# A change to a kernel

A Trainium2 kernel in raw Bass. Each change is traced through the code before it is run; then its result is given, and at the end why.

## The inputs

From the reference program:

~~~python
kernel_name = 'mk_conv_attn_hybrid_d4_conv_nchw128_r4_25f6aa'
~~~

The reference program's inputs, by name, type and shape:

~~~text
x: float32 [16, 32, 16, 16]
L0_conv_w_theta: float32 [4, 32]
L0_conv_w_phi: float32 [4, 32]
L0_conv_w_g: float32 [16, 32]
L0_conv_w_o: float32 [32, 16]
L0_conv_gamma: float32 [1]
L1_conv_gamma: float32 [32]
L1_conv_beta: float32 [32]
L1_conv_W_in: float32 [128, 32]
L1_conv_conv_w: float32 [64, 1, 4]
L1_conv_conv_b: float32 [64]
L1_conv_W_x: float32 [34, 64]
L1_conv_W_dt: float32 [64, 2]
L1_conv_b_dt: float32 [64]
L1_conv_A_log: float32 [64, 16]
L1_conv_D_skip: float32 [64]
L1_conv_W_out: float32 [32, 64]
L1_conv_W_p: float32 [32, 32]
L1_conv_b_p: float32 [32]
L1_conv_s1: float32 [1]
L1_conv_s2: float32 [1]
L2_attn_Wq: float32 [256, 32]
L2_attn_Wk: float32 [256, 32]
L2_attn_Wv: float32 [256, 32]
L2_attn_Wu: float32 [32, 256]
L2_attn_bu: float32 [32]
L2_ffn_router_w: float32 [32, 8]
L2_ffn_router_b: float32 [8]
L2_ffn_expert_w: float32 [8, 32, 32]
L2_ffn_expert_b: float32 [8, 32]
L3_attn_edge_index: int32 [2, 1048576]
L3_attn_edge_values: float32 [1048576]
L3_attn_positions: float32 [65536, 3]
L3_attn_qkv_w: float32 [32, 96]
L3_attn_qkv_b: float32 [96]
L3_attn_proj_w: float32 [32, 32]
L3_attn_proj_b: float32 [32]
L3_attn_gate_w: float32 [4, 1]
L3_attn_gate_b: float32 [4]
L3_ffn_ffn_w1: float32 [33, 19, 32, 128]
L3_ffn_ffn_b1: float32 [33, 19, 128]
L3_ffn_ffn_w2: float32 [33, 19, 128, 32]
L3_ffn_ffn_b2: float32 [33, 19, 32]
L3_ffn_wq: float32 [33, 19, 32, 32]
L3_ffn_wk: float32 [33, 19, 32, 32]
L3_ffn_wv: float32 [33, 19, 32, 32]
L3_ffn_wo: float32 [33, 19, 32, 32]
L3_ffn_attn_mask: bool [33, 19]
L3_ffn_ffn_mask: bool [33, 19]
~~~

## The kernel

This version passes the check below. Parts that the changes do not touch are left out, as marked.

~~~python
from contextlib import ExitStack
import concourse.bass as bass
from concourse import mybir
ALU = mybir.AluOpType
ACT = mybir.ActivationFunctionType
F32 = mybir.dt.float32
BF16 = mybir.dt.bfloat16
I32 = mybir.dt.int32
U32 = mybir.dt.uint32
U8 = mybir.dt.uint8
AX_X = mybir.AxisListType.X
P = 128
C = 32
G = P // C
J = 4
N = 256
NT = J * N
HALF = 512
# ... lines 19 to 21 left out
def hybrid_kernel(nc, a, out):
    with ExitStack() as ctx:
        def sb(name, shape, dt=F32):
            return ctx.enter_context(nc.sbuf_tensor(name, shape, dt))
        def sem(name):
            return ctx.enter_context(nc.semaphore(name))
        ps = ctx.enter_context(nc.psum_tensor("ps", [P, 8, HALF], F32))
        def bank(k, n=1):
            return ps[:, k:k + n, :].rearrange("p a b -> p (a b)")
        ident = sb("ident", [P, P])
# ... lines 32 to 38 left out
        X = sb("X", [P, NT])
        xn = sb("xn", [P, NT])
        sq = sb("sq", [P, NT])
        rstd = sb("rstd", [P, NT])
# ... lines 43 to 64 left out
        S = 16
        PARTS = 3
        BC = PARTS * 2 * S
        w_rows = sb("w_rows", [P, 2, PARTS, 2, S])
        pick_state = sb("pick_state", [BC, S, 2, 64], BF16)
        less_1 = sb("less_1", [BC, 1])
        less_2 = sb("less_2", [BC, 1])
        skip_diag = sb("skip_diag", [P, P])
        late = sb("late", [P, 32 * P])
        parts = late[0:BC, :].bitcast(BF16).rearrange("p (k t) -> p k t", k=2)
        wout_nat = sb("wout_nat", [P, C])
        wout_t = sb("wout_t", [P, C])
        work = sb("work", [P, 23 * NT])
        def area(at, n):
            return work[:, at * NT:(at + n) * NT]
        theta = area(0, 1)
        pool_w = area(1, 1)
        phi_bd = area(2, 1).rearrange("p (j g m) -> p j g m", j=J, g=G)
        gp_bd = area(3, 1).rearrange("p (j g m) -> p j g m", j=J, g=G)
        att = area(4, 2)
        att_t = area(6, 2)
        vb = area(8, 1)
        mx0 = sb("mx0", [P, 32])
        sm0 = sb("sm0", [P, 32])
        rs0 = sb("rs0", [P, 32])
        xi_pad = work[:, 0:16 * 259].rearrange("p (b t) -> p b t", b=B)
        u_act = area(5, 4)
        z_act = area(9, 4)
# ... lines 93 to 99 stand in the diff
        dBu = sb("dBu", [P, 2, NT])
        hst = sb("hst", [P, 2, NT])
        h_buf = [hst[:, 0, :], hst[:, 1, :], area(22, 1)]
        hC = sb("hC", [P, 2, NT])
        b_sb = sb("b_sb", [P, 2, NT])
        bn6 = sb("bn6", [P, J, 6])
        bn2 = sb("bn2", [P, J, 2])
        rs4 = sb("rs4", [P, J])
        H2 = 8
        WT = N // C
        wq2 = sb("wq2", [C, H2, C])
        wk2 = sb("wk2", [C, H2, C])
# ... lines 112 to 124 left out
        vm_buf = [area(12, 1)[:, k * HALF:(k + 1) * HALF] for k in range(2)]
# ... lines 126 to 135 left out
        TT = 2 * J
        lg = area(16, 1)[:, 0 * N:1 * N].rearrange("p (t e) -> p t e", e=E2)
        sel_a = area(16, 1)[:, 1 * N:2 * N].rearrange("p (t e) -> p t e", e=E2)
        sel_b = area(16, 1)[:, 2 * N:3 * N].rearrange("p (t e) -> p t e", e=E2)
        gate = area(16, 1)[:, 3 * N:4 * N].rearrange("p (t e) -> p t e", e=E2)
        top1 = sb("top1", [P, TT * G])
        top2 = sb("top2", [P, TT * G])
        mix = [area(14 + k, 1) for k in range(2)]
        EDGES = a["L3_attn_edge_values"].shape[0]
        EF = EDGES // P
        EC = NT
        NCH = EF // EC
# ... lines 148 to 154 stand in the diff
        SYMBOL = 6
        SPACE = SYMBOL + 1
        PLANES = 4
        e_row = dA[:, :, :].bitcast(I32)
        e_col = dBu[:, :, :].bitcast(I32)
        e_x = hst[:, 0, :].bitcast(I32)
        e_u = hst[:, 1, :]
        e_key = hC[:, 0, :]
        cand = hC[:, 1, 0:SEG]
        k_a = hC[:, 1, SEG:2 * SEG].bitcast(I32)
        k_b = hC[:, 1, 2 * SEG:3 * SEG].bitcast(I32)
        k_key = hC[:, 1, 3 * SEG:4 * SEG].bitcast(I32)
# ... lines 167 to 179 left out
        weight = sb("weight", [P, 1], I32)
# ... lines 181 to 183 left out
        row_hot = [halves(t[:, :, :]).rearrange("p (s r) -> p s r", r=N) for t in (dA, dBu)]
# ... lines 185 to 187 left out
        planes = area(22, 1).rearrange("p (g r) -> p g r", g=G)
        inv_i = hC[:, 1, 0:G * 2 * C].rearrange("p (g c) -> p g c", g=G).bitcast(I32)
        symbols = hC[:, 1, G * 2 * C:G * 2 * C * PLANES].rearrange("p (g k c) -> p g k c", g=G, c=2 * C)
        g_row = dBu[:, 0, 0:GW].bitcast(I32)
        g_col = dBu[:, 1, 0:GW].bitcast(I32)
# ... lines 193 to 220 left out
        k3 = work[:, 6 * NT:6 * NT + J * BL * G * KN].rearrange("p (s g k) -> p s g k", g=G, k=KN)
        q3 = area(2, 4).rearrange("p (s h q) -> p s h q", h=H3, q=C)
        flat2 = lambda t: t[:, :, :].rearrange("p a b -> p (a b)")
        v3 = [flat2(dA), flat2(dBu)]
        vm3 = [flat2(hst), flat2(hC)]
        s3 = [work[:, (14 + 2 * k) * NT:(14 + 2 * k) * NT + G * BL * KN] for k in range(2)]
# ... lines 227 to 242 left out
        p4 = area(8, 1)[:, 0:HALF]
        pt4 = area(9, 1)[:, 0:HALF]
        y4 = area(10, 1)
        w4 = area(11, 1)[:, 0:4 * C].rearrange("p (k c) -> p k c", c=C)
        w1_4 = area(11, 1)[:, HALF:HALF + F]
        w2_4 = area(11, 1)[:, HALF + F:HALF + F + C]
        b1_4 = area(11, 1)[:, HALF + F + C:HALF + F + C + 1]
        b2_4 = area(11, 1)[:, HALF + F + C + 8:HALF + F + C + 9]
# ... lines 251 to 289 left out
        planes_ps = sem("planes_ps")
        planes_sb = sem("planes_sb")
        planes_t = sem("planes_t")
# ... lines 293 to 388 left out
        x2_ps = sem("x2_ps")
        x12 = sem("x12")
        xz_ps = sem("xz_ps")
        xi_used = sem("xi_used")
        z_used = sem("z_used")
        conv0 = sem("conv0")
        conv_done = sem("conv_done")
        u_sb = sem("u_sb")
        dt_ps = sem("dt_ps")
        dt_parts = sem("dt_parts")
        dt_log = sem("dt_log")
        dt_sb = sem("dt_sb")
# ... lines 401 to 411 stand in the diff
        y_ps = sem("y_ps")
        dA_zero = sem("dA_zero")
        dA_sb = sem("dA_sb")
        dbu_done = sem("dbu_done")
        scan_done = sem("scan_done")
        hc_done = sem("hc_done")
        gated = sem("gated")
        mo_ps = sem("mo_ps")
        wp_ps = sem("wp_ps")
        x_new = sem("x_new")
        stored = sem("stored")
        block = ctx.enter_context(nc.Block())
# ... lines 424 to 454 left out
        def load_w2():
            col = lambda v: v.rearrange("(c o) -> c o", o=1)
            for dst, name in ((wq2, "Wq"), (wk2, "Wk"), (wv2, "Wv")):
                yield dst[:, :, :], a["L2_attn_" + name].rearrange("(h e) c -> e h c", e=C)
# ... lines 459 to 493 left out
        def step_weights(at, names, vectors):
            for dst, name in names:
                src = a["L3_ffn_" + name].rearrange("b o x y -> (b o) x y")[bass.ds(at, 1), :, :] \
                    .rearrange("o x y -> (o x) y")
                yield dst, src if src.shape[0] == P else broadcast_rows(src, G)
            for dst, name in vectors:
                src = a["L3_ffn_" + name].rearrange("b o x -> (b o) x")[bass.ds(at, 1), :] \
                    .rearrange("o x -> x o")
                yield dst, src if src.shape[0] == P else broadcast_rows(src, G)
# ... lines 503 to 511 left out
        def hold(eng, s_, value):
            eng.wait_ge(s_, value)
            eng.sem_inc(loop_passed, 1)
        def chained(eng, chain):
            count = [0]
            def link(ins):
                count[0] += 1
                ins.then_inc(chain, 1)
                eng.wait_ge(chain, count[0])
            return link
        def weigh_planes(eng, k, q):
            r = slice(CHUNK * q, CHUNK * (q + 1))
            return eng.tensor_tensor(plane_hot[k],
# ... lines 525 to 532 stand in the diff
                         a["x"].rearrange("(j g) c h w -> (g c) j (h w)", g=G)).then_inc(dma_x, 16)
            def load_edges(first, end):
                for c in range(first, end):
                    if c >= 2:
                        sp.wait_ge(e_used, 2 * (c - 1))
                    for k, dst in ((0, e_row), (1, e_col)):
                        src = a["L3_attn_edge_index"][k, :].rearrange("(p f) -> p f", p=P)
                        sp.dma_start(dst[:, c % 2, :], src[:, c * EC:(c + 1) * EC]).then_inc(dma_e[c % 2], 16)
            load_edges(0, 2)
            sp.wait_ge(zeroed, 2)
            for dst, src in load_w0():
                sp.dma_start(dst, src).then_inc(dma_w0, 16)
            with nc.allow_non_contiguous_dma("small transposed weights"):
                for dst, src in load_w1():
                    sp.dma_start(dst, src).then_inc(dma_w1, 16)
            load_edges(2, NCH)
            sp.wait_ge(w2_zero, 1)
            with nc.allow_non_contiguous_dma("small biases"):
                for dst, src in load_w2():
                    sp.dma_start(dst, src).then_inc(dma_w2, 16)
            sp.wait_ge(w3_zero, 1)
            with nc.allow_non_contiguous_dma("small biases and column slices"):
                for dst, src in load_w3():
                    sp.dma_start(dst, src).then_inc(dma_w3, 16)
            sp.wait_ge(ex_zero, 1)
            for dst, src in load_experts():
                sp.dma_start(dst, src).then_inc(dma_ex, 16)
# ... lines 560 to 565 left out
            with sp.Fori(0, ROUNDS) as outer:
                with sp.If_ne(active, 0):
                    with sp.Fori(0, ROUNDS) as inner:
                        i = outer * ROUNDS + inner
                        with sp.If_ne(active, 0):
# ... lines 571 to 573 left out
                            with nc.allow_non_contiguous_dma("small biases"):
                                with sp.If(attends > 0):
                                    for dst, src in load_attention_step(at):
                                        sp.dma_start(dst, src).then_inc(dma_fa, 16)
                                with sp.Else():
                                    sp.sem_inc(dma_fa, N_STEP)
                                with sp.If(feeds > 0):
                                    for dst, src in load_feeding_step(at):
                                        sp.dma_start(dst, src).then_inc(dma_f, 16)
# ... lines 583 to 591 left out
        def _(pool):
# ... lines 593 to 597 left out
            link(nc.gpsimd.memset(ident[:, :], 0.0))
            link(nc.gpsimd.affine_select(out=ident[:, :], in_=ident[:, :], compare_op=ALU.not_equal,
# ... lines 600 to 617 left out
            for g in range(G):
                r = slice(C * g, C * g + C)
                link(nc.gpsimd.iota(weight[r, :], pattern=[[0, 1]], base=127 + 2 - 16 * SPACE,
# ... lines 621 to 626 left out
            link(nc.gpsimd.tensor_tensor(centerer[:, :], ident[:, :], averager[:, :], ALU.subtract))
            for g in range(G):
                nc.gpsimd.tensor_copy(
                    permuter[:, C * g:C * g + C].rearrange("p (k i) -> p k i", i=8),
                    ident[:, C * g:C * g + C].rearrange("p (i k) -> p k i", k=4))
# ... lines 632 to 639 left out
                                             fill=1.0, base=0, pattern=[[-1, C]], channel_multiplier=1))
            nc.gpsimd.memset(zero_bf[:, :], 0.0).then_inc(consts, 1)
            pool.wait_ge(consts, 2)
            pool.wait_ge(dma_w1, n_w1)
            for k in range(2):
                for part in range(PARTS):
                    for v in range(2):
                        last = nc.gpsimd.tensor_scalar(
                            w_rows[:, k, part, v, :], wx_t[:, 2 + k * S:2 + (k + 1) * S],
                            half_mask[:, 64 * v:64 * v + 1], None, ALU.mult)
            link(last)
            link(nc.gpsimd.memset(less_1[:, :], -1.0))
# ... lines 652 to 657 stand in the diff
            for t in (w_km, r_bd):
                link(nc.gpsimd.memset(t[:, :, :], 0.0))
            nc.gpsimd.tensor_copy(ident_bf[:, :], ident[:, :]).then_inc(w2_zero, 1)
            link(nc.gpsimd.memset(win_mask[:, :], 0.0))
            for h in range(G):
                r = slice(C * h, C * h + C)
                link(nc.gpsimd.affine_select(out=win_mask[r, 0:C], in_=win_mask[r, 0:C], compare_op=ALU.is_gt,
                                             fill=-1e30, base=0, pattern=[[-1, C]], channel_multiplier=1))
                link(nc.gpsimd.affine_select(out=win_mask[r, C:2 * C], in_=win_mask[r, C:2 * C],
                                             compare_op=ALU.is_ge, fill=-1e30, base=0, pattern=[[1, C]],
                                             channel_multiplier=-1))
            pool.wait_ge(bd0_ready, 1)
# ... lines 670 to 692 left out
            def gather(i, done=gathered):
                nc.gpsimd.indirect_dma_start(
                    out=hit[:, i // C, 0, i % C:i % C + 1], out_offset=None,
                    in_=a["L3_attn_edge_values"].rearrange("(e o) -> e o", o=1),
                    in_offset=bass.IndirectOffsetOnAxis(ap=tab_i[:, i:i + 1], axis=0)).then_inc(done, 16)
            for i in range(J * S):
                j, n = i // S, i % S
                if n == 0:
                    pool.wait_ge(dtu_sb, j + 1)
                pool.wait_ge(b_copied, i + 1)
                if i >= 2:
                    pool.wait_ge(scan_done, i - 1)
                nc.gpsimd.tensor_tensor(dBu[:, i % 2, :], dtu[:, j * NT:(j + 1) * NT], b_sb[:, i % 2, :],
# ... lines 706 to 715 stand in the diff
            nc.gpsimd.memset(e_bd, 0.0).then_inc(ex_zero, 1)
            pool.wait_ge(over_sb, 1)
            more = pool.value_load(over_i[0:1, 0:1], min_val=0, max_val=P)
            with pool.If(more > 0):
                pool.wait_ge(gathered, 16 * EARLY)
                with pool.Fori(0, EDGES // (P * GW)) as t:
                    for k, dst in ((0, g_row), (1, g_col)):
                        src = a["L3_attn_edge_index"][k, :].rearrange("(t p f) -> t p f", p=P, f=GW)
                        nc.gpsimd.dma_start(dst, src[bass.ds(t, 1), :, :].rearrange(
                            "o p f -> (o p) f")).then_inc(gen_in, 16)
                    pool.wait_ge(gen_done, t + 1)
                    pool.sem_inc(gen_passed, 1)
                pool.wait_ge(tab_dve, 2)
                for i in range(EARLY):
                    gather(i, gathered_again)
                pool.wait_ge(gathered_again, 16 * EARLY)
            for u in range(16):
                for i in range(EARLY + 2 * u, EARLY + 2 * u + 2):
                    gather(i)
# ... lines 735 to 747 left out
            for h in range(H3):
                for k, dst in ((0, wgt), (1, msk)):
                    nc.gpsimd.dma_start(dst[C * h:C * h + C, :, 0:C],
# ... lines 751 to 755 left out
        def _(act):
            act.wait_ge(proj0, 1)
            nc.scalar.activation(theta, bank(0, 2), ACT.Copy).then_inc(theta_sb, 1)
            act.wait_ge(vb_ps, 1)
            nc.scalar.activation(vb, bank(0, 2), ACT.Copy).then_inc(vb_sb, 1)
# ... lines 761 to 763 left out
            nc.scalar.activation(att_t, bank(0, 4), ACT.Copy).then_inc(attT_sb, 1)
# ... lines 765 to 769 left out
            def inverse_root(dst, src, eps):
                link(nc.scalar.activation(dst, src, ACT.Ln, bias=eps[:, :]))
                return nc.scalar.activation(dst, dst, ACT.Exp, scale=-0.5)
# ... lines 773 to 784 left out
            for i in range(8):
# ... lines 786 to 788 left out
                dst = xi_pad[:, g + 8 * jp:g + 8 * jp + 5:4, 3:259]
                nc.scalar.activation(dst, bank(k).rearrange("p (j n) -> p j n", n=N),
                                     ACT.Copy).then_inc(xi_used, 1)
                act.wait_ge(xz_ps, 2 * i + 2)
                nc.scalar.activation(z_act.rearrange("p (b n) -> p b n", n=N)
                                     [:, g + 8 * jp:g + 8 * jp + 5:4, :],
                                     bank(k + 1).rearrange("p (j n) -> p j n", n=N),
                                     ACT.Silu).then_inc(z_used, 1)
            act.wait_ge(conv0, 1)
            act.wait_ge(xi_used, 8)
            nc.scalar.activation(u_act.rearrange("p (b t) -> p b t", b=B), xi_pad[:, :, 0:N],
                                 ACT.Identity, bias=conv_b[:, :],
                                 scale=conv_w[:, 0:1]).then_inc(conv0, 1)
            for j in range(J):
# ... lines 803 to 816 stand in the diff
                pre = bank(2 * (j % 2), 2)
                nc.scalar.activation(dt_act[:, r], pre, ACT.Abs, bias=b_dt[:, :])
                nc.scalar.activation(dtu[:, r], pre, ACT.Relu, bias=b_dt[:, :]).then_inc(dt_parts, 1)
            act.wait_ge(dt_parts, J)
            link(nc.scalar.activation(dt_act, dt_act, ACT.Exp, scale=-1.0))
# ... lines 822 to 852 stand in the diff
            for g in range(G):
                r = slice(C * g, C * g + C)
                nc.scalar.activation(w_km[r, :, r], bank(6)[r, 0:H2 * C].rearrange("p (h c) -> p h c", c=C),
                                     ACT.Copy, scale=float(C) ** -0.5)
            nc.scalar.activation(w_vu[:, :], bank(7)[:, 0:H2 * C], ACT.Copy).then_inc(w2_sb, 1)
            norm_steps(3, eps5)
            act.wait_ge(normed, 2)
            act.wait_ge(alone_zero, 1)
            for g in range(2):
                r = slice(C * g, C * g + C)
                nc.scalar.activation(alone[r, g, :], xn[r, :], ACT.Copy).then_inc(alone_sb, 1)
            for h in range(H2):
                act.wait_ge(km_ps, h + 1)
                nc.scalar.activation(km[:, :, h, :], bank(2 * (h % 4), 2).rearrange("p (t k) -> p t k", k=C),
                                     ACT.Copy).then_inc(km_sb, 1)
# ... lines 868 to 874 left out
            nc.scalar.activation(gate_t, bank(0, 2)[0:G * E2, :], ACT.Copy).then_inc(gate_copied, 1)
            norm_steps(5, eps5)
            act.wait_ge(dma_w3, n_w3)
            link(nc.scalar.activation(b_qh[:, :], head_scale[:, :], ACT.Copy, scale=b_q3[:, :]))
# ... lines 879 to 889 left out
            for jp in range(2):
# ... lines 891 to 893 left out
                for j in (2 * jp, 2 * jp + 1):
                    act.wait_ge(o3_ps, j + 1)
                    nc.scalar.activation(o3[:, j * N:(j + 1) * N], bank(4 * (j % 2))[:, 0:N],
                                         ACT.Copy).then_inc(o3_sb, 1)
# ... lines 898 to 901 left out
            with act.Fori(0, ROUNDS) as outer:
                with act.If_ne(active, 0):
                    with act.Fori(0, ROUNDS) as inner:
                        i = outer * ROUNDS + inner
                        with act.If_ne(active, 0):
                            attends = act.value_load(ctrl[0:1, 1:2], min_val=0, max_val=1)
                            feeds = act.value_load(ctrl[0:1, 2:3], min_val=0, max_val=1)
                            with act.If(attends > 0):
                                hold(act, attn_pe, ATTN_PE * i + 1)
                                nc.scalar.activation(q4, bank(0, 2), ACT.Copy).then_inc(attn_act, 1)
                                hold(act, attn_pe, ATTN_PE * i + 2)
                                nc.scalar.activation(v4.rearrange("p (g t) -> p g t", g=G), ps[:, 4:8, 0:N],
                                                     ACT.Copy).then_inc(attn_act, 1)
# ... lines 915 to 923 left out
                                nc.scalar.activation(y4, bank(2, 2), ACT.Copy).then_inc(attn_act, 1)
                            with act.Else():
                                act.sem_inc(attn_act, ATTN_ACT)
                            with act.If(feeds > 0):
                                hold(act, dma_f, N_STEP * i + N_STEP)
                                for g in range(G):
                                    hold(act, ffn_pe, FFN_PE * i + g + 1)
                                    nc.scalar.activation(hid[:, g * NT:(g + 1) * NT], bank(2 * g, 2), ACT.Relu,
# ... lines 932 to 937 left out
        def _(dve):
            link = chained(dve, dve_chain)
            V = nc.vector
            EH = HALF
            def edges(first, end):
                for piece in range(first, end):
# ... lines 944 to 959 left out
                    for q in range(EH // SEG):
                        to = 8 * (piece * (EH // SEG) + q)
                        last = V.max(cand[:, to:to + 8], key[:, q * SEG:(q + 1) * SEG])
# ... lines 963 to 970 left out
            for k, dst in ((1, phi_bd), (2, gp_bd)):
                dve.wait_ge(proj0, k + 1)
                link(V.tensor_reduce(pool_w[:, 0:NT // 2],
                                     bank(2 * k, 2).rearrange("p (m b) -> p m b", b=2), AX_X, ALU.max))
                src = pool_w[:, 0:NT // 2].rearrange("p (m a w) -> p m w a", a=2, w=8)
                for g in range(G):
                    r = slice(C * g, C * g + C)
                    last = V.tensor_reduce(
                        dst[r, :, g, :].rearrange("p j (h w) -> p j h w", w=8),
                        pool_w[r, 0:NT // 2].rearrange("p (j h a w) -> p j h w a", j=J, a=2, w=8),
# ... lines 981 to 1010 left out
            def finish_norm(k, dst):
                dve.wait_ge(rstd_sb, k)
                link(V.tensor_tensor(dst, bank(0, 2), rstd[:, :], ALU.mult))
# ... lines 1014 to 1018 left out
            V.tensor_scalar(skip_diag[:, :], ident[:, :], d_skip[:, :], None, ALU.mult).then_inc(skip_sb, 1)
# ... lines 1020 to 1039 left out
            def slot_fields(slots, base, link):
# ... lines 1041 to 1045 left out
                link(V.tensor_scalar(d_ok[:, n], top48[:, n], 0.0, weight[:, :].bitcast(F32), ALU.is_gt,
# ... lines 1047 to 1071 left out
            def planes_to_table(dst, base, link):
                weights = ps[:, 4:8, 0:2 * C]
                shares = ps[:, 4:8, 2 * C:2 * C * PLANES].rearrange("p g (k c) -> p g k c", c=2 * C)
# ... lines 1075 to 1088 left out
                return V.tensor_reduce(dst, number.rearrange("p g c -> p c g"), AX_X, ALU.max)
# ... lines 1090 to 1095 left out
            link(V.tensor_scalar(weight[:, :], weight[:, :], 23, None, ALU.logical_shift_left))
            slot_fields(SLOTS, p_base[:, 0:1], link).then_inc(cols_sb, 1)
            dve.wait_ge(cols_sb, 1)
            for q in range(2):
                hot_rows(q, q).then_inc(rows_sb, 1)
            dve.wait_ge(conv0, 2)
            for j in range(J):
                r = slice(j * NT, (j + 1) * NT)
                uj = u_act[:, r].rearrange("p (b t) -> p b t", t=N)
                for k in range(1, 4):
                    ins = V.scalar_tensor_tensor(uj, xi_pad[:, 4 * j:4 * j + 4, k:k + N],
                                                 conv_w[:, k:k + 1], uj, ALU.mult, ALU.add)
                    if k < 3:
                        link(ins)
# ... lines 1110 to 1148 stand in the diff
                dve.wait_ge(y_ps, S * (j + 1))
                V.tensor_tensor(z_act[:, r], z_act[:, r], bank(6, 2), ALU.mult).then_inc(gated, 1)
            state_scan(0)
            for i in range(J * S):
                j, n = i // S, i % S
                k = i % 2
                if i + 1 < J * S:
                    state_scan(i + 1)
                dve.wait_ge(scan_done, i + 1)
                dve.wait_ge(c_ps, i + 1)
                if i >= 2:
                    dve.wait_ge(y_ps, i - 1)
# ... lines 1161 to 1171 stand in the diff
            dve.wait_ge(mo_ps, 1)
            link(V.scalar_tensor_tensor(xn[:, :], x1[:, :], s1[:, :], bank(0, 2), ALU.mult, ALU.add))
            V.scalar_tensor_tensor(xn[:, :], x2[:, :], s2[:, :], xn[:, :], ALU.mult,
                                   ALU.add).then_inc(norm_in, 1)
            finish_norm(2, xn[:, :])
            V.tensor_scalar(xn[:, :], xn[:, :], ln_g[:, :], ln_b[:, :], ALU.mult, ALU.add).then_inc(normed, 1)
            dve.wait_ge(wp_ps, 1)
            V.scalar_tensor_tensor(X[:, :], bank(4, 2), b_p[:, :], X[:, :], ALU.add,
                                   ALU.add).then_inc(x_new, 1)
            more = dve.value_load(over_i[0:1, 0:1], min_val=0, max_val=P)
            with dve.If(more > 0):
                flink = chained(dve, gen_frame)
                dve.wait_ge(gathered, 16 * EARLY)
                flink(V.memset(tab[:, :], 0.0))
                GEN = 44
                with dve.Fori(0, EDGES // (P * GW)) as t:
# ... lines 1188 to 1209 left out
                    V.tensor_copy(planes, ps[:, 4:8, 0:N]).then_inc(gen_sb, 1)
# ... lines 1211 to 1336 left out
            def block_scores(j):
# ... lines 1338 to 1341 left out
                V.tensor_tensor(two(s3[k]), ps[:, 4 * k:4 * k + 4, 0:2 * G * KN],
# ... lines 1343 to 1404 left out
            def counted(chain, base, done):
                def link_(ins):
                    done[0] += 1
                    ins.then_inc(chain, 1)
                    hold(dve, chain, base + done[0])
# ... lines 1410 to 1413 left out
            with dve.Fori(0, ROUNDS) as outer:
                with dve.If_ne(active, 0):
                    with dve.Fori(0, ROUNDS) as inner:
                        i = outer * ROUNDS + inner
                        with dve.If_ne(active, 0):
# ... lines 1419 to 1421 left out
                            with dve.If(attends > 0):
                                done = [0]
                                alink = counted(attn_chain, ATTN_LINKS * i, done)
# ... lines 1425 to 1444 left out
                                assert done[0] + 1 == ATTN_LINKS
# ... lines 1446 to 1448 left out
                            done = [1]
                            slink = counted(step_chain, (FIND + 1) * i, done)
# ... lines 1451 to 1458 left out
                            assert done[0] == FIND + 1, done[0]
# ... lines 1460 to 1463 left out
        def _(pe):
            T = nc.tensor
            def keep_warm(count, k):
                for _ in range(count):
                    T.matmul(bank(k), zero_bf[:, :], mask_bf[:, :, :].rearrange("p i t -> p (i t)"),
                             start=True, stop=True, skip_group_check=True)
            def both_halves(k, weight, src):
                for h in range(2):
                    last = T.matmul(bank(k + h), weight, src[:, h * HALF:(h + 1) * HALF],
# ... lines 1473 to 1497 left out
            for j in range(J):
                for h in range(2):
                    for q in range(2):
                        at = (2 * j + h) * N + q * P
                        last = T.transpose(bank(j)[:, q * N + h * P:q * N + h * P + P], att[:, at:at + P],
                                           ident[:, :])
# ... lines 1504 to 1512 left out
            def channel_norm(k, src):
                pe.wait_ge(norm_in, k)
                both_halves(0, centerer[:, :], src).then_inc(centred, 1)
# ... lines 1516 to 1525 left out
            for i in range(8):
# ... lines 1527 to 1532 left out
                for part in range(2):
                    for v, src in ((0, x1), (1, x2)):
                        last = T.matmul(bank(k + part)[64 * v:64 * v + 64, :],
                                        win_t[r, 64 * part:64 * part + 64],
                                        src[r, jp * HALF:(jp + 1) * HALF], start=True, stop=True)
                    last.then_inc(xz_ps, 1)
            def clear_planes():
                for g in range(G):
                    r = slice(C * g, C * g + C)
                    last = T.matmul(bank(4 + g)[:, 0:2 * P], zero_bf[r, :],
                                    zero_bf[r, :].unsqueeze(1).to_broadcast([C, 2, P]), start=True,
                                    stop=False, skip_group_check=True)
                return last
            def put_chunk(k, ends):
                for s_ in range(CHUNK):
                    for g in range(G):
                        r = slice(C * g, C * g + C)
                        last = T.matmul(bank(4 + g)[:, 0:N], plane_hot[k][r, s_, :, :].rearrange("p k c -> p (k c)"),
                                        row_hot[k][r, s_, :], start=False, stop=(ends and s_ == CHUNK - 1),
                                        skip_group_check=True)
                return last
            def turn_planes():
                for g in range(G):
                    for h in range(2):
                        last = T.transpose(
                            bank(4 + g)[:, 0:2 * P].rearrange("p (k h c) -> p k h c", h=2, c=C)[:, :, h, :],
                            planes[:, g, h * P:(h + 1) * P], ident[:, :])
                return last
            pe.wait_ge(xi_used, 8)
            pe.wait_ge(z_used, 8)
            pe.wait_ge(consts, 2)
            clear_planes()
            pe.wait_ge(cols_sb, 1)
            T.matmul(bank(4)[0:1, HALF - 1:HALF], over[:, 0:1], one_col[:, :], start=True, stop=True,
                     skip_group_check=True)
            def take_chunk(q):
                pe.wait_ge(rows_sb, q + 1)
# ... lines 1570 to 1599 stand in the diff
                                    start=True, stop=True)
                return last
            def add_state(i):
                j, n = i // S, i % S
                if i == 0:
                    pe.wait_ge(tab_dve, 1)
                if n == 0:
                    if j > 0:
                        pe.wait_ge(gated, j)
                    for h in range(2):
                        T.matmul(bank(6 + h), skip_diag[:, :],
                                 u_act[:, j * NT + h * HALF:j * NT + (h + 1) * HALF], start=True, stop=False)
                pe.wait_ge(hc_done, i + 1)
                for h in range(2):
                    last = T.matmul(bank(6 + h), ident[:, :], hC[:, i % 2, h * HALF:(h + 1) * HALF],
                                    start=False, stop=(n == S - 1))
                last.then_inc(y_ps, 1)
            AHEAD = 3
            for i in range(-AHEAD, J * S):
                j, n = i // S, i % S
                if i + AHEAD < J * S:
                    if i + AHEAD > 0:
                        pe.wait_ge(b_copied, i + AHEAD)
                    spread(0, i + AHEAD, 0).then_inc(b_ps, 1)
                if i < 0:
                    continue
                if i >= 1:
                    pe.wait_ge(hc_done, i)
# ... lines 1628 to 1638 stand in the diff
                j, g = b // G, b % G
                last = T.matmul(bank(j // 2)[C * g:C * g + C, N * (j % 2):N * (j % 2) + N], wout_t[:, :],
                                z_act[:, b * N:(b + 1) * N], start=True, stop=True)
            last.then_inc(mo_ps, 1)
            channel_norm(2, xn)
            pe.wait_ge(dma_w2, n_w2)
            pe.wait_ge(wu_ready, 1)
            for h in range(H2):
                for g in range(G):
                    r = slice(C * g, C * g + C)
                    T.matmul(bank(6)[r, C * h:C * h + C], wk2[:, h, :], wq2[:, h, :], start=True, stop=True)
                    last = T.matmul(bank(7)[r, C * h:C * h + C], wv2[:, h, :], wu_t[:, C * h:C * h + C],
# ... lines 1651 to 1663 left out
            with pe.If(more > 0):
                pe.wait_ge(w2_sb, 1)
                with pe.Fori(0, EDGES // (P * GW)) as t:
# ... lines 1667 to 1671 left out
                    turn_planes().then_inc(gen_t, 1)
# ... lines 1673 to 1684 left out
            for k in range(2):
                T.matmul(bank(6 + k), zero_bf[:, :], mask_bf[:, :, :].rearrange("p i t -> p (i t)"),
                         start=True, stop=False, skip_group_check=True)
            def unit(u):
                return u // 4, u // 2 % 2, u % 2
            def unit_scores(u):
# ... lines 1691 to 1694 left out
                for d in range(2):
# ... lines 1696 to 1698 left out
                    T.matmul(sb_, ident_bf[:, :], mask_bf[:, :, :].rearrange("p i t -> p (i t)"),
                             start=True, stop=False, skip_group_check=True)
                    for m in range(WT):
                        width = 2 * C if m < WT - 1 else C
                        q0 = j * N + m * C
                        last = T.matmul(sb_[:, 2 * C * m + C:2 * C * m + C + width],
                                        km[:, j * WT + m, 4 * hg:4 * hg + 4, :].rearrange("p h k -> p (h k)"),
                                        alone[:, g, q0:q0 + width],
                                        start=False, stop=(m == WT - 1), skip_group_check=True)
# ... lines 1708 to 1710 left out
                T.matmul(bank(4 + k), w_vu[:, 4 * hg * C:4 * (hg + 1) * C],
                         alone[:, g, jp * HALF:(jp + 1) * HALF], start=True, stop=True).then_inc(v2_ps, 1)
            def unit_output(u):
# ... lines 1714 to 1718 left out
                for d in range(2):
                    for m in range(WT):
                        width = 2 * C if m < WT - 1 else C
                        q0 = d * N + m * C
                        p0 = d * HALF + 2 * C * m + C
                        last = T.matmul(bank(6 + jp)[r, q0:q0 + width],
                                        vm_buf[k][:, d * N + m * C:d * N + m * C + C],
                                        pt_buf[k][:, p0:p0 + width], start=False,
                                        stop=(u == 15 and m == WT - 1), skip_group_check=True)
# ... lines 1728 to 1745 left out
            def combine(t):
# ... lines 1747 to 1749 left out
                for e in range(E2):
                    last = T.matmul(o, mix[t % 2][:, P * e:P * e + P], ident[:, :], start=False,
                                    stop=(e == E2 - 1))
                last.then_inc(y2_part, 1)
            for t in range(TT):
# ... lines 1755 to 1758 left out
                for k in range(2):
                    o = bank(4 + 2 * (t % 2) + k)
                    last = T.matmul(o, xn[:, t * P:t * P + P], ebd[:, k * HALF:(k + 1) * HALF], start=True,
                                    stop=True)
                last.then_inc(ex_ps, 1)
                if t == 1:
                    pe.wait_ge(gate_sb, 1)
                    for q in range(TT):
                        last = T.transpose(bank(q // 4)[0:G * E2, P * (q % 4):P * (q % 4) + P],
                                           gate[:, G * q:G * q + G, :].rearrange("p g e -> p (g e)"), ident[:, :])
# ... lines 1769 to 1778 left out
            for jp in range(2):
# ... lines 1780 to 1782 left out
                for g in range(G):
                    last = T.matmul(bank(4 * jp + g), w_v3[C * g:C * g + C, :, :].rearrange("p h c -> p (h c)"),
                                    xn[C * g:C * g + C, jp * HALF:(jp + 1) * HALF], start=True, stop=True)
# ... lines 1786 to 1821 left out
            def per_batch(k, weight, src):
                for g in range(G):
                    r = slice(C * g, C * g + C)
                    for h in range(2):
                        last = T.matmul(bank(k + h)[r, :], weight[r, :], src[r, h * HALF:(h + 1) * HALF],
# ... lines 1827 to 1831 left out
            with pe.Fori(0, ROUNDS) as outer:
                with pe.If_ne(active, 0):
                    with pe.Fori(0, ROUNDS) as inner:
                        i = outer * ROUNDS + inner
                        with pe.If_ne(active, 0):
                            attends = pe.value_load(ctrl[0:1, 1:2], min_val=0, max_val=1)
                            feeds = pe.value_load(ctrl[0:1, 2:3], min_val=0, max_val=1)
                            with pe.If(attends > 0):
# ... lines 1840 to 1850 left out
                                for b in range(B):
# ... lines 1852 to 1859 left out
                                    for kh in range(2):
                                        for qh in range(2):
                                            last = T.transpose(bank(1)[:, kh * N + qh * P:kh * N + qh * P + P],
                                                               p4[:, qh * N + kh * P:qh * N + kh * P + P],
                                                               ident[:, :])
# ... lines 1865 to 1876 left out
                            with pe.If(feeds > 0):
# ... lines 1878 to 1880 left out
                                for g in range(G):
                                    r = slice(C * g, C * g + C)
                                    for h in range(2):
                                        last = T.matmul(bank(2 * g + h), w1_4[r, :], h4[r, h * HALF:(h + 1) * HALF],
                                                        start=True, stop=True)
                                    last.then_inc(ffn_pe, 1)
                                for g in range(G):
                                    hold(pe, ffn_act, G * i + g + 1)
                                    for h in range(2):
                                        last = T.matmul(bank(h)[C * g:C * g + C, :], w2_4,
                                                        hid[:, g * NT + h * HALF:g * NT + (h + 1) * HALF],
# ... lines 1892 to 1926 left out
~~~

## The check

Each version is built for the chip and then run in the instruction-level simulator with its race detector on. The run must end, and the outputs must be finite and agree with the reference within bounds. A version can fail by a data race, a semaphore race, a deadlock, NaN or inf, wrong values, a read of memory that it has not written, or a refusal by the build. The simulator fills memory that was never written with NaN and refuses most reads of bytes that still belong to an earlier tile.

## Change 1, to the kernel above

~~~diff
--- before.py
+++ after.py
@@ -93,7 +93,7 @@
         dt_act = area(13, 4)
         dtu = area(17, 4)
         rounded = [area(21, 1)[0:BC, k * HALF:(k + 1) * HALF].bitcast(BF16) for k in range(2)]
-        rest = [area(k, 1)[0:BC, :] for k in range(2)]
+        minus = sb("minus", [BC, 2, BC], BF16)
         x1 = sb("x1", [P, NT])
         x2 = sb("x2", [P, NT])
         dA = sb("dA", [P, 2, NT])
@@ -148,7 +148,6 @@
         SEG = 256
         SLOTS = 48
         CELLS = N * C
-        UNDER_SCAN = 16
         EARLY = 32
         CHUNK = 16
         GW = CHUNK
@@ -401,11 +400,8 @@
         dtu_sb = sem("dtu_sb")
         w_rows_sb = sem("w_rows_sb")
         skip_sb = sem("skip_sb")
-        compact_ps = sem("compact_ps")
-        round_1 = sem("round_1")
-        rest_1 = sem("rest_1")
-        round_2 = sem("round_2")
-        parts_sb = sem("parts_sb")
+        part_ps = [sem(f"part_ps{k}") for k in range(2)]
+        part_round = [sem(f"part_round{k}") for k in range(2)]
         b_ps = sem("b_ps")
         b_copied = sem("b_copied")
         c_ps = sem("c_ps")
@@ -525,8 +521,8 @@
                                      col_hot[:, r, :].unsqueeze(2).to_broadcast([P, CHUNK, PLANES, C]),
                                      weighed[:, r, :].unsqueeze(3).to_broadcast([P, CHUNK, PLANES, C]),
                                      ALU.mult)
-        SPLIT = (1, 8)
-        ROUND_1, REST_1, ROUND_2, REST_2 = 3, 2, 6, 5
+        dA_ps = bank(4, 2)
+        part_bank = [ps[0:BC, 2 * k:2 * k + 2, :].rearrange("p a b -> p (a b)") for k in range(2)]
         @block.sync
         def _(sp):
             sp.dma_start(X[:, :].rearrange("p (j n) -> p j n", j=J),
@@ -652,6 +648,8 @@
             link(nc.gpsimd.memset(less_1[0:C, :], 0.0))
             link(nc.gpsimd.memset(less_2[:, :], 0.0))
             link(nc.gpsimd.memset(less_2[2 * C:3 * C, :], -1.0))
+            for k, less in ((0, less_1), (1, less_2)):
+                nc.gpsimd.tensor_scalar(minus[:, k, :], ident[0:BC, 0:BC], less[:, :], None, ALU.mult)
             nc.gpsimd.tensor_copy(pick_state[:, :, :, :],
                                   diag[0:BC, :].rearrange("p (v n) -> p n v", v=2).unsqueeze(3)
                                   .to_broadcast([BC, S, 2, 64])).then_inc(w_rows_sb, 1)
@@ -706,10 +704,8 @@
                                         ALU.mult).then_inc(dbu_done, 1)
                 if i == 1:
                     pool.wait_ge(tab_dve, 1)
-                if i % 4 == 1:
-                    gather(i // 4)
-            for i in range(UNDER_SCAN, EARLY):
-                gather(i)
+                if i % 2 == 1:
+                    gather(i // 2)
             pool.wait_ge(x_new, 2)
             nc.gpsimd.memset(alone, 0.0).then_inc(alone_zero, 1)
             nc.gpsimd.memset(eb_bd, 0.0)
@@ -803,14 +799,6 @@
                 act.wait_ge(conv_done, j + 1)
                 r = slice(j * NT, (j + 1) * NT)
                 nc.scalar.activation(u_act[:, r], u_act[:, r], ACT.Silu).then_inc(u_sb, 1)
-            def round_part(c, src, done):
-                nc.scalar.activation(rounded[c % 2], src, ACT.Copy).then_inc(done, 1)
-            for k in range(2):
-                act.wait_ge(compact_ps, k + 1)
-                round_part(k, ps[0:BC, 2 * k:2 * k + 2, :].rearrange("p a b -> p (a b)"), round_1)
-            for k in range(2):
-                act.wait_ge(rest_1, k + 1)
-                round_part(k, rest[k], round_2)
             for j in range(J):
                 r = slice(j * NT, (j + 1) * NT)
                 act.wait_ge(dt_ps, j + 1)
@@ -822,31 +810,32 @@
             for j in range(J):
                 r = slice(j * NT, (j + 1) * NT)
                 nc.scalar.activation(dt_act[:, r], dt_act[:, r], ACT.Ln, bias=1.0).then_inc(dt_log, 1)
-            for i in range(J * S):
-                j, n = i // S, i % S
+            for j in range(1, J):
+                for r in range(PARTS):
+                    act.wait_ge(part_ps[0], PARTS * j + r + 1)
+                    dst = rounded[0] if r < PARTS - 1 else parts[:, 0, j * NT:(j + 1) * NT]
+                    nc.scalar.activation(dst, part_bank[0], ACT.Copy).then_inc(part_round[0], 1)
+            def copy_b(i):
                 act.wait_ge(b_ps, i + 1)
                 if i >= 2:
                     act.wait_ge(dbu_done, i - 1)
                 nc.scalar.activation(b_sb[:, i % 2, :], bank(0, 2), ACT.Copy).then_inc(b_copied, 1)
-                if i >= 2:
-                    act.wait_ge(scan_done, i - 1)
+            copy_b(0)
+            copy_b(1)
+            for i in range(J * S):
+                j, n = i // S, i % S
                 if i == 0:
                     act.wait_ge(dA_zero, 1)
+                else:
+                    act.wait_ge(scan_done, i)
                 if n == 0:
                     act.wait_ge(dt_sb, j + 1)
                 src = dt_act[:, j * NT:(j + 1) * NT].rearrange("p (b t) -> p b t", t=N)
-                dst = dA[:, i % 2, :].rearrange("p (b t) -> p b t", t=N)
+                dst = dA_ps.rearrange("p (b t) -> p b t", t=N)
                 nc.scalar.activation(dst[:, :, 1:], src[:, :, 1:], ACT.Exp,
                                      scale=a_neg[:, n:n + 1]).then_inc(dA_sb, 1)
-                for k in range(2):
-                    c = 2 * (j + 1) + k
-                    if j < J - 1 and n == SPLIT[k] + ROUND_1:
-                        act.wait_ge(compact_ps, c + 1)
-                        act.wait_ge(parts_sb, c - 1)
-                        round_part(c, ps[0:BC, 4:6, :].rearrange("p a b -> p (a b)"), round_1)
-                    if j < J - 1 and n == SPLIT[k] + ROUND_2:
-                        act.wait_ge(rest_1, c + 1)
-                        round_part(c, rest[k], round_2)
+                if i + 2 < J * S:
+                    copy_b(i + 2)
             norm_steps(2, eps5)
             act.wait_ge(w2_ps, 1)
             act.wait_ge(w2_zero, 1)
@@ -1110,39 +1099,38 @@
                 ins.then_inc(conv_done, 1)
             dve.wait_ge(hot_used, 1)
             hot_rows(0, 2).then_inc(rows_sb, 1)
-            def take_off_1(c, src):
-                dve.wait_ge(round_1, c + 1)
-                V.scalar_tensor_tensor(rest[c % 2], rounded[c % 2], less_1[:, :], src, ALU.mult,
-                                       ALU.add).then_inc(rest_1, 1)
-            def take_off_2(c):
-                dve.wait_ge(round_2, c + 1)
-                j = c // 2
-                V.scalar_tensor_tensor(parts[:, c % 2, j * NT:(j + 1) * NT], rounded[c % 2], less_2[:, :],
-                                       rest[c % 2], ALU.mult, ALU.add).then_inc(parts_sb, 1)
-            for k in range(2):
-                take_off_1(k, ps[0:BC, 2 * k:2 * k + 2, :].rearrange("p a b -> p (a b)"))
-            for k in range(2):
-                take_off_2(k)
+            def round_part(k, j, r):
+                dve.wait_ge(part_ps[k], PARTS * j + r + 1)
+                dst = rounded[k] if r < PARTS - 1 else parts[:, k, j * NT:(j + 1) * NT]
+                V.tensor_copy(dst, part_bank[k]).then_inc(part_round[k], 1)
+            for r in range(PARTS):
+                for k in range(2):
+                    round_part(k, 0, r)
             for j in range(J):
+                if j > 0:
+                    for r in range(PARTS - 1):
+                        round_part(1, j, r)
                 r = slice(j * NT, (j + 1) * NT)
                 dve.wait_ge(dt_log, j + 1)
                 V.tensor_tensor(dt_act[:, r], dt_act[:, r], dtu[:, r], ALU.add).then_inc(dt_sb, 1)
                 dve.wait_ge(dt_sb, j + 1)
                 V.tensor_tensor(dtu[:, r], dt_act[:, r], u_act[:, r], ALU.mult).then_inc(dtu_sb, 1)
+                if j > 0:
+                    round_part(1, j, PARTS - 1)
             dve.wait_ge(planes_ps, 1)
             V.tensor_copy(planes, ps[:, 4:8, 0:N]).then_inc(planes_sb, 1)
             dve.wait_ge(planes_t, 1)
             V.tensor_copy(over_i[:, :], bank(4)[0:1, HALF - 1:HALF]).then_inc(over_sb, 1)
             link(planes_to_table(tab[:, :], g_base[:, 0, :], link))
             table_indices(link).then_inc(tab_dve, 1)
-            V.memset(dA[:, :, 0:NT:N], 0.0).then_inc(dA_zero, 1)
+            V.memset(dA_ps[:, 0:NT:N], 0.0).then_inc(dA_zero, 1)
             def state_scan(i):
                 k = i % 2
                 dve.wait_ge(dbu_done, i + 1)
                 dve.wait_ge(dA_sb, i + 1)
                 if i >= 3:
                     dve.wait_ge(hc_done, i - 2)
-                V.tensor_tensor_scan(h_buf[i % 3], dA[:, k, :], dBu[:, k, :], 0.0, ALU.mult,
+                V.tensor_tensor_scan(h_buf[i % 3], dA_ps, dBu[:, k, :], 0.0, ALU.mult,
                                      ALU.add).then_inc(scan_done, 1)
             def gate_group(j):
                 r = slice(j * NT, (j + 1) * NT)
@@ -1161,11 +1149,6 @@
                 V.tensor_tensor(hC[:, k, :], h_buf[i % 3], bank(2, 2), ALU.mult).then_inc(hc_done, 1)
                 if n == 0 and j > 0:
                     gate_group(j - 1)
-                for q in range(2):
-                    if j < J - 1 and n == SPLIT[q] + REST_1:
-                        take_off_1(2 * (j + 1) + q, ps[0:BC, 4:6, :].rearrange("p a b -> p (a b)"))
-                    if j < J - 1 and n == SPLIT[q] + REST_2:
-                        take_off_2(2 * (j + 1) + q)
             gate_group(J - 1)
             dve.wait_ge(dma_w2, n_w2)
             V.transpose(wu_t[:, :], wu_nat[:, :]).then_inc(wu_ready, 1)
@@ -1570,30 +1553,38 @@
                 pe.wait_ge(hot_sb, q + 1)
                 ends = q == SLOTS // CHUNK - 1
                 put_chunk(q % 2, ends).then_inc(planes_ps if ends else hot_used, 1)
-            def compact(k, j, to):
+            def compact(k, j, r):
+                src = u_act[:, j * NT:(j + 1) * NT]
+                weight = w_rows[:, k, :, :, :].rearrange("p a v n -> p (a v n)")
+                if r > 0:
+                    src, weight = rounded[k], minus[:, r - 1, :]
+                    pe.wait_ge(part_round[k], PARTS * j + r)
+                elif j > 0:
+                    pe.wait_ge(part_round[k], PARTS * j)
                 for h in range(2):
-                    last = T.matmul(bank(to + h)[0:BC, :],
-                                    w_rows[:, k, :, :, :].rearrange("p a v n -> p (a v n)"),
-                                    u_act[:, j * NT + h * HALF:j * NT + (h + 1) * HALF], start=True, stop=True)
-                last.then_inc(compact_ps, 1)
+                    last = T.matmul(bank(2 * k + h)[0:BC, :], weight, src[:, h * HALF:(h + 1) * HALF],
+                                    start=r == 0, stop=r == PARTS - 1, skip_group_check=True)
+                last.then_inc(part_ps[k], 1)
             for q in range(SLOTS // CHUNK - 1):
                 take_chunk(q)
-            pe.wait_ge(u_sb, J)
-            for k in range(2):
-                compact(k, 0, 2 * k)
             for j in range(J):
-                if j < 2:
-                    pe.wait_ge(rest_1, j + 1)
-                else:
+                pe.wait_ge(u_sb, j + 1)
+                if j >= 2:
                     pe.wait_ge(dt_parts, j - 1)
                 both_halves(2 * (j % 2), w_dt[:, :], u_act[:, j * NT:(j + 1) * NT]).then_inc(dt_ps, 1)
+            pe.wait_ge(dt_parts, J)
             take_chunk(SLOTS // CHUNK - 1)
-            pe.wait_ge(planes_sb, 1)
-            turn_planes().then_inc(planes_t, 1)
-            pe.wait_ge(dt_parts, J)
+            for j in range(J):
+                for r in range(PARTS):
+                    for k in range(2):
+                        compact(k, j, r)
+                if j == 0:
+                    pe.wait_ge(planes_sb, 1)
+                    turn_planes().then_inc(planes_t, 1)
             def spread(k, i, to):
                 j, n = i // S, i % S
-                pe.wait_ge(parts_sb, 2 * j + k + 1)
+                if i == 0:
+                    pe.wait_ge(part_round[k], PARTS * J)
                 for h in range(2):
                     last = T.matmul(bank(to + h), pick_state[:, n, :, :].rearrange("p v i -> p (v i)"),
                                     parts[:, k, j * NT + h * HALF:j * NT + (h + 1) * HALF],
@@ -1628,11 +1619,6 @@
                 spread(1, i, 2).then_inc(c_ps, 1)
                 if i >= 1:
                     add_state(i - 1)
-                for k in range(2):
-                    if j < J - 1 and n == SPLIT[k]:
-                        if j + k > 0:
-                            pe.wait_ge(rest_1, 2 * (j + 1) + k)
-                        compact(k, j + 1, 4)
             add_state(J * S - 1)
             pe.wait_ge(gated, J)
             for b in range(B):
~~~

### Trace

1. The hunks in order.
 - `rest` (areas 0 and 1) goes; `minus`, [96, 2, 96] BF16, is new in SBUF (384 bytes per partition).
 - `UNDER_SCAN` goes.
 - Semaphores `compact_ps`, `round_1`, `rest_1`, `round_2`, `parts_sb` become `part_ps[2]`, `part_round[2]`.
 - `dA_ps = bank(4, 2)` and `part_bank[k]` (banks 2k, 2k+1) are new.
 - Pool writes `minus`, and gathers at every odd i.
 - ACT loses the rounding, rounds half 0 for j = 1..3, and writes exp into PSUM banks 4 and 5, single-buffered.
 - DVE rounds half 0 for j = 0 and half 1 for every j; the scan reads PSUM.
 - PE subtracts rounded parts by matmul accumulation, all before the scan loop.

2. Pool `minus`. `tensor_scalar(minus[:, k, :], ident[0:BC, 0:BC], less[:, :], None, ALU.mult)` reads `less_1` and `less_2`, whose memsets are linked, and `ident`, written through links. The next `tensor_copy(pick_state ...)` increments `w_rows_sb`; the `minus` writes have no increment. Does PE order itself after them? Pool is a strict FIFO, and the `pick_state` increment comes later on the same engine; the old code likewise covered Pool writes by a later increment (`nc.gpsimd.tensor_copy(ident_bf...)`, `w_rows` loops with only `last` linked). PE must be ordered behind those writes, by a wait on `w_rows_sb` or by another wait; no printed line of `compact` or its callers waits on `w_rows_sb`. The lines 1504 to 1599 are partly left out, and the old `compact` read `w_rows` with no printed wait either, so an omitted wait exists or another wait serves. In the simulator an unordered reader would be flagged, but the deciding line is not printed. DVE read `less_1` in the old `take_off_1`, also without a printed wait.

3. Values of `minus`. less_1 is -1 except 0 in rows 0..31; less_2 is -1 in rows 64..95. Partition index of `parts` is (part, v, n), part p at 32p. Residual after round r: every row starts at B; bank r=1 becomes B - rounded for rows 32..95; rows 0..31 stay B. Round 2: `rounded` holds bf16(B - hi) in rows 64..95, subtracted there. Final: part 0 = hi, part 1 = bf16(B-hi), part 2 = bf16 of the remainder. `minus` as stationary is diagonal, so lhsT.T @ rhs gives the diagonal scaling. The split is right.

4. Dtypes on PE. r=0 is F32 weight by F32 `u_act`; r>0 is BF16 by BF16, both accumulating into F32 PSUM. `start=r == 0` clears the bits in banks 2k+h, quadrants 0..2, and the later ones add. On the chip, partial reads between are allowed: the Trainium skill (PSUM page) says that the hardware allows a synchronised mid-group read. Both operands start at partition 0, shape [128, 96] by [128, 512] for r=0 and [96, 96] by [96, 512] for r>0, output [96, 512] in one bank.

5. `part_ps` and `part_round` counting. PE increments `part_ps[k]` once per (j, r), 12 each. Rounders: k=0, j=0 on DVE (3), then ACT for j=1..3 (9); k=1 all on DVE. `compact(k, j, r)` waits 3j + r for r>0 and 3j for r=0, j>0. Rounder waits 3j+r+1. Each chain alternates: compact 3j+r+1, then round. For k=0 the increments move from DVE to ACT at 3: ACT's first needs part_ps[0] >= 4, which PE posts after part_round[0] >= 3. So the increments are ordered.

6. Single-buffered `rounded[k]`: the writer for r=1 overwrites data read by the r=1 matmul; it waits part_ps 3j+2, posted by that matmul. At the next j, r=0 writes after part_ps 3(j+1)+1, later than the r=2 matmul. Ordered. `rounded` lies in area 21, rows 0..95, halves of 512 F32 = 1024 BF16, matching `part_bank` size 1024. `h_buf` uses area 22; no overlap.

7. Deadlock over order. PE: dt matmuls for j = 0..3, `dt_parts` J, last chunk, then compacts. ACT: u Silu, dt Abs/Relu for all j, exp, Ln, then half-0 rounds. DVE: `hot_rows(0, 2)`, rounds of j=0, `round_part(1, j, ..)`. `take_chunk(2)` waits rows_sb 3 and hot_sb 3; DVE issues `hot_rows(0,2)` before the rounds after `hot_used`. PE j=0: r=0 k=0,1; r=1 waits part_round 1; DVE alternates r then k, matching. After j=0 PE waits `planes_sb`. DVE `planes_sb` comes only after the whole `for j in range(J)` loop: DVE at j=1 runs `round_part(1, 1, 0)`, waiting `part_ps[1]` >= 4. PE posts that 4th increment only in `compact(1, 1, 0)`, placed after `if j == 0: pe.wait_ge(planes_sb, 1)`. Is there another increment of `planes_sb`? The only one printed is `V.tensor_copy(planes, ps[:, 4:8, 0:N]).then_inc(planes_sb, 1)`, after the DVE loop.

8. Checking that cycle with numbers. DVE loop j=0: waits dt_log 1 (ACT reaches it, since it depends only on dt_ps), dt_sb, dtu_sb; no rounds. j=1: `round_part(1, 1, 0)` waits part_ps[1] >= PARTS*1+0+1 = 4. PE has issued compact(1,0,0..2), so part_ps[1] = 3, then stands at `wait_ge(planes_sb, 1)` with value 0. The diff shows the `if j == 0:` inside `for j in range(J)` after the r loop. DVE cannot pass to `planes_sb`, and PE cannot pass to compact(1, 1, 0). ACT meanwhile waits part_ps[0] >= 4, also from PE. Could the name `planes_sb` be posted elsewhere? The If(more) path uses `gen_sb`, and it sits later on DVE. The cycle stands on every schedule.

9. Remaining places. PSUM exp: ACT writes banks 4 and 5 after `scan_done` i; `dA_zero` is posted after `planes_to_table` reads. The scan has PSUM as one tensor input and SBUF as the other, which is legal. DVE `state_scan(i+1)` needs dA_sb i+2, which ACT posts after scan_done i+1; no loop there. `copy_b(i+2)` needs dbu_done i+1 and b_ps i+3, and PE runs three ahead, waiting b_copied i+AHEAD; consistent. `gather` of 32 at odd i up to 63 equals EARLY. None of these comes before the stall.

10. Forecast: PE waits for `planes_sb` after the j=0 compacts, while DVE must first take rounds of j=1 to 3 that only PE can feed. This is certain on every schedule and precedes any value check. The `minus` ordering before `compact` rests on unprinted lines and is secondary. A hang is expected.

Verdict before the run: it deadlocks (chance of passing: 4 in 100).

### Result

The version deadlocked.

~~~text
DeadlockException: Deadlock detected!
simulate(): machine quiescent with 65 timeline(s) still parked — deadlock:
  core 0 I-1184: parked on SemWait { wait: SyncWait { sync_type: semaphore, id: 234, ant_name: Some("part_ps0"), wait_mode: sem_ge_imm, wait_value: Some(4), wait_reg: None }, receive_overhead_ns: 8 }
  core 0 I-206: parked on SemWait { wait: SyncWait { sync_type: semaphore, id: 158, ant_name: Some("ex_zero"), wait_mode: sem_ge_imm, wait_value: Some(1), wait_reg: None }, receive_overhead_ns: 0 }
  core 0 I-2296: parked on SemWait { wait: SyncWait { sync_type: semaphore, id: 235, ant_name: Some("part_ps1"), wait_mode: sem_ge_imm, wait_value: Some(4), wait_reg: None }, receive_overhead_ns: 7 }
[cut]
~~~

## Trying a fix

Steps 7 and 8 found this cycle. Likely I-1184 is ACT, parked on `part_ps0` at 4, and I-2296 is DVE, on `part_ps1` at 4, while PE holds both at 3; `ex_zero` follows. The listing is cut. PE must turn the planes after its last compact.

~~~diff
--- before.py
+++ after.py
@@ -1579,5 +1579,5 @@
                     for k in range(2):
                         compact(k, j, r)
-                if j == 0:
+                if j == J - 1:
                     pe.wait_ge(planes_sb, 1)
                     turn_planes().then_inc(planes_t, 1)
~~~

All 12 compacts of each half are issued before PE waits for `planes_sb`, so ACT and DVE finish their rounds and DVE reaches the copy. The compacts stay in banks 0 to 3 and the planes in 4 to 7, so the later turn meets no new access. Counts and space stay the same. The remaining risk is a fault the stall hid: the order of `minus` before PE, or of PSUM banks 4 and 5 during the scan. Chance of passing: 83 in 100.

The patched version passed the check.

The run confirms that moving the turn behind the last compact ends the stall, and the race detector raised nothing; the patched version was not run on a chip. The patch cures the fault with one condition. It gives up the plane transposes between the compacts of j = 0 and j = 1. The DVE copy into `planes` is the other place to mend: issued before the DVE loop, it would keep the early turn.

## Why change 1 failed

The deciding rule comes from the code: an in-order engine must not wait for an increment that its partner posts only behind a wait that this engine has still to feed.

In the passing kernel the copy also stood after the DVE loop. There the loop waited on another engine only for `dt_log`, and PE issued the matmuls behind it before its wait on `planes_sb`.

A chip would hang too (not run): the Trainium skill's page on hangs lists unsatisfiable semaphore waits as a cause.

The trace in hindsight. The forecast of a hang was right, and steps 7 and 8 decided it.

Step 8 is false in "waits dt_log 1 (ACT reaches it, since it depends only on dt_ps), dt_sb, dtu_sb": DVE waits on `dt_log` and `dt_sb` only, and increments `dtu_sb`. The finding does not depend on it.

Step 2 rested on left-out lines for the PE wait before reading `minus`, and its "omitted wait exists or another wait serves" was a guess. The patched version keeps those `minus` lines and the check raised nothing there, but it does not show which wait orders PE's read after those writes.

To carry over. When work is moved across a wait or an increment, write down for each engine the last count it posts before each wait, and check that the partner needs no higher count before it posts what that wait needs.
